# A change to a kernel

A Trainium2 kernel in raw Bass. Each change is traced through the code before it is run; then its result is given, and at the end why.

## The inputs

From the reference program:

~~~python
kernel_name = 'mk_cond_resid_d4_seqx_r8_958dd9'
~~~

The reference program's inputs, by name, type and shape:

~~~text
x: float32 [128, 32, 256]
itok_B_1_198: int32 [128]
itok_Bx257_0_4111: int32 [128, 257]
itok_B_37_3939: int32 [128]
itok_B_0_6: int32 [128]
itok_B_0_7: int32 [128]
fside_8xS_0: float32 [8, 32]
L0_cond_weights: float32 [200, 32, 32]
L1_cond_Wq: float32 [256, 256]
L1_cond_Wk: float32 [128, 256]
L1_cond_Wv: float32 [128, 256]
L1_cond_Wo: float32 [256, 256]
L1_cond_q_norm_scale: float32 [32]
L1_cond_k_norm_scale: float32 [32]
L1_cond_k_blocks: float32 [4112, 4, 16, 32]
L1_cond_v_blocks: float32 [4112, 4, 16, 32]
L2_cond_W: float32 [256, 256]
L2_cond_A: float32 [8, 16, 256]
L2_cond_Bm: float32 [8, 256, 16]
L2_cond_scalings: float32 [8]
L3_cond_weights: float32 [8, 32, 32]
~~~

## The kernel

This version passes the check below. Parts that the changes do not touch are left out, as marked.

~~~python
import numpy as np
import concourse.bass as bass
from concourse import mybir
from contextlib import ExitStack
F32 = mybir.dt.float32
I32 = mybir.dt.int32
ALU = mybir.AluOpType
ACT = mybir.ActivationFunctionType
AX = mybir.AxisListType
P = 128
B, T, D = 128, 32, 256
ROWS = B * T
BPT = P // T
TILES = ROWS // P
G, GSZ, HD = 4, 2, 32
H = G * GSZ
QK = (H + G) * HD
KV = G * HD
BLK = 16
NBLK = 257
CACHE = 4112
WINDOW = 128
SCALE = 256.0 ** -0.5
EPS = 1e-6
THETA = 10000.0
ROW_G = BLK * HD
ROW_B = G * ROW_G
WS = 3
NW = B * WS
RS = 11
RSP = 12
KEYS = RS * BLK
KC = KEYS // 2
PH = 4
PB = B // PH
PROWS = PB * T
UROWS = PROWS // 2
OFFS = WINDOW + BLK - 2
BIG = 1 << 20
NEG = -1.0e30
RANK = 16
NAD = P // RANK
TP = NBLK + 15
LAG = 3
STEPS = PB + LAG + 1
UNIT_AT = PB // 2 + LAG + 2
PIECES = {0: ("y", 0), 1: ("y", 1), 3: ("lo", 0)}
# ... lines 48 to 50 left out
TWO_PI_HI = 6.28125
TWO_PI_LO = float(2 * np.pi - 6.28125)
MAGIC = 12582912.0
PI = float(np.float32(3.1415925))
INV_FREQ = (np.float32(1.0) / np.float32(THETA) ** (np.arange(HD // 2, dtype=np.float32) / np.float32(HD // 2))).astype(np.float32)
def build(nc, a, dbg=None):
    ctx = ExitStack()
    with ctx:
        def sb(name, shape, dt=F32):
            return ctx.enter_context(nc.sbuf_tensor(name, shape, dt))
        def sem(name):
            return ctx.enter_context(nc.semaphore(name))
        def dram(name, shape, dt=F32):
            return nc.dram_tensor(name, shape, dt, kind="Internal").ap()
# ... lines 65 to 76 left out
        merged_k = dram("merged_k", [NW, ROW_B])
        merged_v = dram("merged_v", [NW, ROW_B])
        merged_v_by_head = merged_v.rearrange("n (g e) -> (n g) e", g=G)
        k_slots = dram("k_slots", [2, B * RSP], I32)
        v_slots = dram("v_slots", [2, B * G * RSP], I32)
# ... lines 82 to 97 left out
        gain = sb("gain", [P, H + G, HD])
        mask_wide = sb("mask_wide", [P, KEYS + OFFS])
        mask_at = sb("mask_at", [1, B], I32)
        eps_t = sb("eps_t", [P, 1])
        slot_idx = sb("slot_idx", [P, PH, 2 * 3 + 2 * RSP], I32)
# ... lines 103 to 106 left out
        own_any = sb("own_any", [P, WS * BLK], I32)
# ... lines 108 to 110 left out
        row_new = arena[:, 0:12288].rearrange("p (s e) -> p s e", s=WS * BLK)
        blk_k = arena[:, 12288:18432].rearrange("p (j e) -> p j e", j=WS)
        blk_v = arena[:, 18432:24576].rearrange("p (j e) -> p j e", j=WS)
# ... lines 114 to 156 left out
        r_int = sb("r_int", [P, 2 * RSP + 2 * G * RSP], I32)
        n_idx_bc = sb("n_idx_bc", [P, B], I32)
        ring = sb("ring", [P, 8032])
        def cut(at, n):
            return ring[:, at:at + n]
        PAIR = 2 * P
        xt = [cut(512 * s, 512).rearrange("p (i d) -> p i d", i=2) for s in range(2)]
        w0_bd = [cut(1024 + 256 * s, 256).rearrange("p (i n) -> p i n", i=2) for s in range(2)]
        x1t = [cut(1536 + 512 * s, 512).rearrange("p (c r) -> p c r", c=2) for s in range(2)]
        sq = [cut(2560 + 512 * s, 512) for s in range(2)]
        nrm, gained, rot_c, rot_s = (cut(3584 + 512 * n, 512) for n in range(4))
        kv_o = [cut(5632 + 512 * s, 512).rearrange("p (i n) -> p i n", i=2) for s in range(2)]
        q_o = kv_o
        qt = [cut(6656 + 512 * s, 512).rearrange("p (h r) -> p h r", h=GSZ) for s in range(2)]
        ssum = [cut(7680 + 16 * s, 16) for s in range(2)]
        rstd = [cut(7712 + 16 * s, 16) for s in range(2)]
        rtmp = [cut(7744 + 16 * s, 16) for s in range(2)]
# ... lines 174 to 181 left out
        SR, PR = 2, 4
# ... lines 183 to 198 left out
        bank = [ctx.enter_context(nc.psum_tensor(f"bank{i}", [P, 512], F32)) for i in range(8)]
# ... lines 200 to 207 left out
        S = {n: sem(n) for n in names}
        block = ctx.enter_context(nc.Block())
        PAIRS = TILES // 2
        def rounds(eng, do, last):
            def static(r):
                do(r, r % 2, lambda lo, hi=99: lo <= r < hi)
            for r in range(4):
                static(r)
            with eng.Fori(2, PAIRS // 2) as turn:
                for s in range(2):
                    do(2 * turn + s, s, lambda lo, hi=99: True)
            for r in range(PAIRS, last):
                static(r)
        def phases(eng, do):
            do(0, False, True)
            with eng.Fori(1, PH - 1) as ph:
                do(ph, True, True)
            do(PH - 1, True, False)
        def hold(eng):
            eng.sem_inc(S["held"], 1)
        @block.sync
        def _(sp):
# ... lines 230 to 258 left out
            sp.dma_start(b3_nat[:, :], b3_by_b.rearrange("(i j) d -> i (j d)", j=BPT)).then_inc(S["wgath_back"], 16)
            sp.wait_ge(S["dve_tab"], 1)
            sp.dma_start(writer_keys.rearrange("(b j) -> b j", j=WS), wkey).then_inc(S["keys_out"], 16)
            sp.wait_ge(S["keys_out"], 16)
            sp.dma_start(wkey_bc, writer_keys.rearrange("(o w) -> o w", o=1).broadcast_to([P, NW])).then_inc(S["keys_back"], 16)
            def pair_at(n):
                return bass.ds(n * PAIR if isinstance(n, int) else sp.snap(n * PAIR), PAIR)
            def a1(r, s, on):
                if on(0, PAIRS):
                    here = pair_at(r)
                    if on(2):
                        sp.wait_ge(S["l0_done"], r - 1)
                    hold(sp)
                    sp.dma_start(xt[s], x_rows[here, :].rearrange("(i p) d -> p i d", p=P)
                                 ).then_inc(S[f"xt_in{s}"], 16)
                if on(1, PAIRS + 1):
                    here = pair_at(r - 1)
                    sp.wait_ge(S["x1_ready"], r)
                    hold(sp)
                    sp.dma_start(x1_T.rearrange("c p r -> p c r")[:, :, here], x1t[1 - s]
                                 ).then_inc(S[f"x1_out{1 - s}"], 16)
                if on(3, PAIRS + 3):
                    here = pair_at(r - 3)
                    sp.wait_ge(S["rows_ready"], r - 2)
                    sp.wait_ge(S["v_copied"], r - 2)
                    hold(sp)
                    sp.dma_start(new_rows[here, :].rearrange("(i p) d -> p i d", p=P), kv_o[1 - s]
                                 ).then_inc(S[f"rows_out{1 - s}"], 16)
            rounds(sp, a1, PAIRS + 3)
            sp.wait_ge(S["dve_tab"], 2)
            for n in range(2):
                sp.dma_start(k_slots[n].rearrange("(b e) -> b e", e=RSP), r_int[:, RSP * n:RSP * n + RSP]).then_inc(S["slots_out"], 16)
                sp.dma_start(v_slots[n].rearrange("(b e) -> b e", e=G * RSP),
                             r_int[:, 24 + 48 * n:24 + 48 * n + 48]).then_inc(S["slots_out"], 16)
            sp.wait_ge(S["slots_out"], 64)
            for n in range(2):
                sp.dma_start(slot_idx[:, :, 3 * n:3 * n + 3],
                             k_slots[n].rearrange("(h p u) -> p h u", p=P, u=3)).then_inc(S["slots_back"], 16)
                sp.dma_start(slot_idx[:, :, 6 + RSP * n:6 + RSP * n + RSP],
                             v_slots[n].rearrange("(h p r) -> p h r", p=P, r=RSP)).then_inc(S["slots_back"], 16)
            for s in range(2):
                sp.wait_ge(S[f"x1_out{s}"], 16 * (PAIRS // 2))
            def a2(r, s, on):
                if on(0, PAIRS):
                    here = pair_at(r)
                    if on(2):
                        sp.wait_ge(S["q_done"], r - 1)
                    else:
                        sp.wait_ge(S["kv_done"], PAIRS)
                    hold(sp)
                    sp.dma_start(x1t[s], x1_T.rearrange("c p r -> p c r")[:, :, here]
                                 ).then_inc(S[f"x1_in{s}"], 16)
                if on(3, PAIRS + 3):
                    here = pair_at(r - 3)
                    sp.wait_ge(S["qt_ready"], r - 2)
                    hold(sp)
                    sp.dma_start(q_T.rearrange("h p r -> p h r")[:, :, here], qt[1 - s]
                                 ).then_inc(S[f"qt_out{1 - s}"], 16)
            rounds(sp, a2, PAIRS + 3)
            sp.wait_ge(S["merged_done"], 1)
            sp.dma_start(merged_k.rearrange("(b j) e -> b j e", j=WS), blk_k).then_inc(S["merged_out"], 16)
            sp.wait_ge(S["merged_done"], 2)
            sp.dma_start(merged_v.rearrange("(b j) e -> b j e", j=WS), blk_v).then_inc(S["merged_out"], 16)
            for s in range(2):
                sp.wait_ge(S[f"qt_out{s}"], 16 * (PAIRS // 2))
            def store(ph, i):
                sp.wait_ge(S["l3_moved"], 8 * ph + i + 1)
                sp.dma_start(out_rows[bass.ds(ph * PROWS + i * P, P), :], o_t[i % 2]).then_inc(S[f"out_done{i % 2}"], 16)
            def load_q(ph, half):
                sp.dma_start(qT_ph[:, :, half * UROWS:(half + 1) * UROWS],
                             q_T.rearrange("h p r -> p h r")[:, :, bass.ds(ph * PROWS + half * UROWS, UROWS)]).then_inc(S[f"q_in{half}"], 16)
            def load_x1(ph, half):
                sp.dma_start(xT_ph[:, :, half * UROWS:(half + 1) * UROWS],
                             x1_T.rearrange("c p r -> p c r")[:, :, bass.ds(ph * PROWS + half * UROWS, UROWS)]
                             ).then_inc(S[f"x1_unit{half}"], 16)
# ... lines 334 to 356 left out
        def _(pool):
            g = nc.gpsimd
            steps = [0]
            def link(ins):
                ins.then_inc(S["pool_step"], 1)
                steps[0] += 1
                pool.wait_ge(S["pool_step"], steps[0])
# ... lines 364 to 405 left out
            pool.wait_ge(S["pool_step"], steps[0])
            g.memset(cols[:, 15:16], 0.0).then_inc(S["pool_const"], 1)
            pool.wait_ge(S["wgath_back"], 16 * 9)
            def a1(r, s, on):
                if on(0, PAIRS):
                    if on(2):
                        pool.wait_ge(S["l0_done"], r - 1)
                    for i in range(2):
                        g.tensor_tensor(w0_bd[s][:, i, :].rearrange("p (j d) -> p j d", j=BPT),
                                        w0_all[:, bass.ds(r * 2 + i, 1), :].broadcast_to([P, BPT, T]),
                                        same_b[:, :, None].broadcast_to([P, BPT, T]), op=ALU.mult).then_inc(S["bd0_ready"], 1)
                    pool.wait_ge(S["bd0_ready"], 3 * r + 2)
                    g.tensor_tensor(w0_bd[s], w0_bd[s], ident[:, None, :].broadcast_to([P, 2, P]), op=ALU.add
                                    ).then_inc(S["bd0_ready"], 1)
            rounds(pool, a1, PAIRS)
            pool.wait_ge(S["own_known"], 1)
            for j in range(WS):
                for dst, src in ((blk_k, k_by_block), (blk_v, v_by_block)):
                    g.indirect_dma_start(dst[:, j, :], None, src, bass.IndirectOffsetOnAxis(ap=w_idx[:, j:j + 1], axis=0),
                                         bounds_check=CACHE - 1, oob_is_err=False).then_inc(S["blk_in"], 16)
            g.memset(arena[:, 0:12288], 0.0).then_inc(S["new_zero"], 1)
            pool.wait_ge(S["new_zero"], 1)
            for s in range(2):
                pool.wait_ge(S[f"rows_out{s}"], 16 * (PAIRS // 2))
            for n in range(WS * BLK):
                g.indirect_dma_start(row_new[:, n, :], None, new_rows, bass.IndirectOffsetOnAxis(ap=own_idx[:, n:n + 1], axis=0),
                                     bounds_check=ROWS - 1, oob_is_err=False).then_inc(S["rows_in"], 16)
            pool.wait_ge(S["slots_back"], 64)
            pool.wait_ge(S["merged_out"], 32)
            def gather(n, i):
                done = ("orig_in", "merged_in")[n]
                if i < 3:
                    g.indirect_dma_start(k_raw[:, i].rearrange("p g o d -> p (g o d)"), None, (k_by_block, merged_k)[n],
                                         bass.IndirectOffsetOnAxis(ap=slot_now[:, 3 * n + i:3 * n + i + 1], axis=0),
                                         bounds_check=(CACHE, NW)[n] - 1, oob_is_err=False).then_inc(S[done], 16)
                else:
                    r = i - 3
                    c = 6 + RSP * n + r
                    g.indirect_dma_start(v_raw[:, ROW_G * r:ROW_G * (r + 1)], None, (v_by_head, merged_v_by_head)[n],
                                         bass.IndirectOffsetOnAxis(ap=slot_now[:, c:c + 1], axis=0),
                                         bounds_check=(CACHE, NW)[n] * G - 1, oob_is_err=False).then_inc(S[done], 16)
            NG = 3 + RS
            g.tensor_copy(slot_now[:, :], slot_idx[:, 0, :]).then_inc(S["slots_now"], 1)
            pool.wait_ge(S["slots_now"], 1)
            for n in range(2):
                for i in range(NG):
                    gather(n, i)
                pool.wait_ge(S["orig_in"], 16 * NG)
            def spread_w3(ph, i):
                g.tensor_tensor(w3_bd[i % 4].rearrange("p (j d) -> p j d", j=BPT),
                                w3_all[:, bass.ds(ph * 8 + i, 1), :].broadcast_to([P, BPT, T]),
                                same_b[:, :, None].broadcast_to([P, BPT, T]), op=ALU.mult).then_inc(S["bd3_ready"], 1)
                pool.wait_ge(S["bd3_ready"], 16 * ph + 2 * i + 1)
                g.tensor_tensor(w3_bd[i % 4], w3_bd[i % 4], ident[:, :], op=ALU.add).then_inc(S["bd3_ready"], 1)
            def phase(ph, later, more):
                for b in range(PB + 1):
# ... lines 462 to 509 left out
        NWT = len(wtr)
        @block.tensor
        def _(pe):
# ... lines 513 to 520 left out
            pe.wait_ge(S["wgath_back"], 16 * 9)
            pe.wait_ge(S["wtr_moved"], NWT)
            nc.tensor.transpose(bank[6][:, 0:TILES], b3_nat[:, :], ident[0:TILES, 0:TILES]).then_inc(S["wtr_done"], 1)
            def a1(r, s, on):
                if on(0, PAIRS):
                    if on(2):
                        pe.wait_ge(S["x1_ready"], r - 1)
                    pe.wait_ge(S["bd0_ready"], 3 * r + 3)
                    pe.wait_ge(S[f"xt_in{s}"], 16 + 8 * (r - s))
                    for i in range(2):
                        for c in range(2):
                            last = mm(bank[s][:, c * PAIR + i * P:c * PAIR + i * P + P], xt[s][:, i, c * P:c * P + P],
                                      w0_bd[s][:, i, :], start=True, stop=True)
                    last.then_inc(S["l0_done"], 1)
                if on(1, PAIRS + 1):
                    pe.wait_ge(S["x1_ready"], r)
                    if on(3):
                        pe.wait_ge(S["dve_a"], 6 * (r - 2))
                        pe.wait_ge(S["v_copied"], r - 2)
                    for i in range(2):
                        for c in range(2):
                            last = mm(bank[3 - s][:, i * 256:i * 256 + 256], x1t[1 - s][:, c, i * P:i * P + P],
                                      wqkv[:, c, D:2 * D], start=c == 0, stop=c == 1)
                    last.then_inc(S["kv_done"], 1)
            rounds(pe, a1, PAIRS + 1)
            def a2(r, s, on):
                if on(0, PAIRS):
                    pe.wait_ge(S[f"x1_in{s}"], 16 + 8 * (r - s))
                    if on(2):
                        pe.wait_ge(S["dve_q"], 6 * (r - 1))
                    for i in range(2):
                        for c in range(2):
                            last = mm(bank[4 + s][:, i * 256:i * 256 + 256], x1t[s][:, c, i * P:i * P + P],
                                      wqkv[:, c, 0:D], start=c == 0, stop=c == 1)
                    last.then_inc(S["q_done"], 1)
                if on(2, PAIRS + 2):
                    pe.wait_ge(S["q_ready"], r - 1)
                    if on(4):
                        pe.wait_ge(S["qt_ready"], r - 3)
                    for h in range(GSZ):
                        for i in range(2):
                            last = nc.tensor.transpose(bank[6 + s][:, h * PAIR + i * P:h * PAIR + i * P + P],
                                                       q_o[s][:, i, h * P:h * P + P], ident[:, :])
                    last.then_inc(S["qtr_done"], 1)
            rounds(pe, a2, PAIRS + 2)
            def finish(w, piece, first):
                unit, half = w
                r0 = UROWS * half
                what, q = piece
                if what == "y":
                    if q == 0:
                        pe.wait_ge(S["o_moved"], 2 * unit + 2)
                        if not first:
                            pe.wait_ge(S["lo_moved"], unit)
                            pe.wait_ge(S["x3_moved"], 4 * unit)
                    for h in range(GSZ):
                        last = mm(bank[5 + q][:, :], woT[:, h, q * P:q * P + P], oT_ph[:, h, r0:r0 + UROWS],
                                  start=h == 0, stop=h == GSZ - 1)
                    last.then_inc(S["y_done"], 1)
                elif what == "lo":
                    pe.wait_ge(S["y_moved"], 2 * unit + 2)
                    for c in range(2):
                        last = mm(bank[5][:, :], aT[:, c, :], xT_ph[:, c, r0:r0 + UROWS], start=c == 0, stop=c == 1)
                    last.then_inc(S["lo_done"], 1)
                elif what == "x3":
                    pe.wait_ge(S["lo_moved"], unit + 1)
                    if q or not first:
                        pe.wait_ge(S["x3_moved"], 4 * unit + q)
                    rr = slice(r0 + q * P, r0 + q * P + P)
                    for c in range(2):
                        mm(bank[6][:, 0:D], xT_ph[:, c, rr], wT[:, c, :], start=c == 0, stop=False)
                    mm(bank[6][:, 0:D], low[:, q * P:q * P + P], bT[:, :], start=False, stop=True).then_inc(S["x3_done"], 1)
                else:
                    pe.wait_ge(S["x3_moved"], 4 * unit + q + 1)
                    pe.wait_ge(S["bd3_ready"], 8 * unit + 2 * q + 2)
                    if q or not first:
                        pe.wait_ge(S["l3_moved"], 4 * unit + q)
                    mm(bank[7][:, 0:D], w3_bd[q], x3[q % 2], start=True, stop=True).then_inc(S["l3_done"], 1)
# ... lines 599 to 601 left out
                def v_transposes(count):
                    for n in range(vt[0], vt[0] + count):
                        c, d4 = n // 8, n % 8
                        if n >= 2:
                            pe.wait_ge(S["vtr_moved"], 16 * ph + n - 1)
                        for d in range(4):
                            dd = 4 * d4 + d
                            last = nc.tensor.transpose(bank[2 + n % 2][0:KC, d * P:d * P + P],
                                                       v_raw[:, c * KC * HD + dd:(c + 1) * KC * HD:HD], ident[:, :])
                        last.then_inc(S["vtr_done"], 1)
                    vt[0] += count
# ... lines 613 to 671 left out
        def _(dve):
            v = nc.vector
            steps = [0]
            def link(ins):
                ins.then_inc(S["dve_pre"], 1)
                steps[0] += 1
                dve.wait_ge(S["dve_pre"], steps[0])
# ... lines 679 to 741 left out
            v.tensor_scalar(wkey[:, 2:3], wkey[:, 2:3], -1.0, None, ALU.add).then_inc(S["dve_tab"], 1)
# ... lines 743 to 768 left out
            def normed_heads(ps, heads, rs, gain_t, at, chain, base):
                n = 2 * heads * HD
                v4 = lambda t: t[:, 0:n].rearrange("p (i h d) -> p i h d", i=2, d=HD)
                v.tensor_tensor(v4(nrm), ps, rs.rearrange("p (i h) -> p i h", i=2)[:, :, :, None].broadcast_to([P, 2, heads, HD]),
                                op=ALU.mult).then_inc(S[chain], 1)
                dve.wait_ge(S[chain], base + 2)
                v.tensor_tensor(v4(gained), v4(nrm), gain_t[:, None].broadcast_to([P, 2, heads, HD]), op=ALU.mult
                                ).then_inc(S[chain], 1)
                dve.wait_ge(S[chain], base + 3)
                v.tensor_tensor(v4(rot_c), v4(gained), cos2[:, at, :][:, :, None, :].broadcast_to([P, 2, heads, HD]),
                                op=ALU.mult).then_inc(S[chain], 1)
                for half in range(2):
                    o, m = half * 16, 16 - half * 16
                    v.tensor_tensor(v4(rot_s)[:, :, :, o:o + 16], v4(gained)[:, :, :, m:m + 16],
                                    sin2[:, at, o:o + 16][:, :, None, :].broadcast_to([P, 2, heads, 16]), op=ALU.mult
                                    ).then_inc(S[chain], 1)
            dve.wait_ge(S["act_pre"], 4)
            def a1(r, s, on):
                if on(1, PAIRS + 1):
                    dve.wait_ge(S["sq_done"], r)
                    v.reduce_sum(ssum[1 - s][:, 0:2 * G], sq[1 - s][:, 0:2 * KV].rearrange("p (h d) -> p h d", d=HD), axis=AX.X
                                 ).then_inc(S["ms_done"], 1)
                if on(2, PAIRS + 2):
                    base = 6 * (r - 2)
                    dve.wait_ge(S["sqrt_done"], r - 1)
                    if on(3):
                        dve.wait_ge(S["rows_ready"], r - 2)
                    v.reciprocal(rstd[s][:, 0:2 * G], rtmp[s][:, 0:2 * G]).then_inc(S["dve_a"], 1)
                    dve.wait_ge(S["dve_a"], base + 1)
                    normed_heads(bank[2 + s][:, :].rearrange("p (i h d) -> p i h d", i=2, d=HD)[:, :, 0:G, :], G, rstd[s][:, 0:2 * G],
                                 gain[:, H:H + G, :], bass.ds((r - 2) * 2, 2), "dve_a", base)
                    dve.wait_ge(S["dve_a"], base + 6)
                    if on(4):
                        dve.wait_ge(S[f"rows_out{s}"], 8 * (r - 2 - s))
                    v.tensor_tensor(kv_o[s][:, :, 0:KV], rot_c[:, 0:2 * KV].rearrange("p (i n) -> p i n", i=2),
                                    rot_s[:, 0:2 * KV].rearrange("p (i n) -> p i n", i=2), op=ALU.add).then_inc(S["rows_ready"], 1)
            rounds(dve, a1, PAIRS + 2)
            for r in range(RSP):
# ... lines 807 to 812 left out
            for n, t in enumerate((r_a, r_b)):
                link(v.tensor_copy(r_int[:, RSP * n:RSP * n + RSP].rearrange("p (q u) -> p q u", u=3),
                                   t.rearrange("p (u q) -> p q u", u=3)))
                for g in range(G):
                    link(v.tensor_scalar(r_int[:, 24 + 48 * n + RSP * g:24 + 48 * n + RSP * g + RSP], t, float(G), float(g),
                                         ALU.mult, ALU.add))
            v.engine_nop().then_inc(S["dve_tab"], 1)
            def a2(r, s, on):
                if on(0, PAIRS):
                    dve.wait_ge(S["qsq_done"], r + 1)
                    v.reduce_sum(ssum[s][:, 0:2 * H], sq[s].rearrange("p (h d) -> p h d", d=HD), axis=AX.X
                                 ).then_inc(S["qms_done"], 1)
                if on(1, PAIRS + 1):
                    t, base = 1 - s, 6 * (r - 1)
                    dve.wait_ge(S["qsqrt_done"], r)
                    if on(2):
                        dve.wait_ge(S["q_ready"], r - 1)
                    else:
                        dve.wait_ge(S["rows_ready"], PAIRS)
                    v.reciprocal(rstd[t], rtmp[t]).then_inc(S["dve_q"], 1)
                    dve.wait_ge(S["dve_q"], base + 1)
                    normed_heads(bank[4 + t][:, :].rearrange("p (i h d) -> p i h d", i=2, d=HD), H, rstd[t],
                                 gain[:, 0:H, :], bass.ds((r - 1) * 2, 2), "dve_q", base)
                    dve.wait_ge(S["dve_q"], base + 6)
                    if on(3):
                        dve.wait_ge(S["qtr_done"], r - 2)
                    elif on(1, 2):
                        for n in range(2):
                            dve.wait_ge(S[f"rows_out{n}"], 16 * (PAIRS // 2))
                    v.tensor_tensor(q_o[t].rearrange("p i n -> p (i n)"), rot_c, rot_s, op=ALU.add).then_inc(S["q_ready"], 1)
            rounds(dve, a2, PAIRS + 1)
            dve.wait_ge(S["blk_in"], 16 * 6)
            dve.wait_ge(S["rows_in"], 16 * WS * BLK)
            for kv, blk in enumerate((blk_k, blk_v)):
                for j in range(WS):
                    out = blk[:, j, :].rearrange("p (g o d) -> p g o d", g=G, o=BLK)
                    data = row_new[:, j * BLK:(j + 1) * BLK, kv * KV:(kv + 1) * KV].rearrange("p o (g d) -> p g o d", g=G)
                    for g in range(G):
                        link(v.copy_predicated(out[:, g], own_any[:, j * BLK:(j + 1) * BLK, None].broadcast_to([P, BLK, HD]), data[:, g]))
                v.engine_nop().then_inc(S["merged_done"], 1)
            def finish(w, piece, first):
                unit, half, batch0, turn = w
                r0 = UROWS * half
                what, q = piece
                if what == "y":
                    dve.wait_ge(S[f"x1_unit{half}"], 16 * turn)
                    dve.wait_ge(S["y_done"], 2 * unit + q + 1)
                    v.tensor_tensor(xT_ph[:, q, r0:r0 + UROWS], bank[5 + q][:, :], xT_ph[:, q, r0:r0 + UROWS],
                                    op=ALU.add).then_inc(S["y_moved"], 1)
                elif what == "lo":
                    dve.wait_ge(S["lo_done"], unit + 1)
                    if not first:
                        dve.wait_ge(S["x3_done"], 4 * unit)
                    v.tensor_tensor(low[:, :].rearrange("p (b t) -> p b t", t=T),
                                    bank[5][:, :].rearrange("p (b t) -> p b t", t=T),
                                    adapt[:, bass.ds(batch0, 16)][:, :, None].broadcast_to([P, 16, T]),
                                    op=ALU.mult).then_inc(S["lo_moved"], 1)
            def phase(ph, later, more):
                def expand(q4):
                    if q4 % 4 == 0:
                        dve.wait_ge(S[f"q_in{q4 // 4}"], 16 * (ph + 1))
                    if q4 >= 2:
                        dve.wait_ge(S["s_done"], ph * PB + BPT * (q4 - 1))
                    for g in range(G):
                        last = v.tensor_scalar(
                            q_bd[q4 % 2][:, :, g, :].rearrange("p b (h t) -> p b h t", h=GSZ),
                            qT_ph[:, :, P * q4:P * q4 + P].rearrange("p h (b t) -> p b h t", b=BPT),
                            head_scale[:, g:g + 1], None, ALU.mult)
                    last.then_inc(S["qbd_ready"], 1)
# ... lines 882 to 952 left out
        def _(act):
            s_ = nc.scalar
            act.wait_ge(S["angles_ready"], 2)
            s_.activation(sin2[:, :, 0:16], turn_b, ACT.Sin, scale=-1.0).then_inc(S["act_pre"], 1)
            s_.activation(sin2[:, :, 16:32], turn_b, ACT.Sin).then_inc(S["act_pre"], 1)
            for half in range(2):
                s_.activation(cos2[:, :, 16 * half:16 * half + 16], turn_c, ACT.Sin).then_inc(S["act_pre"], 1)
            def a1(r, s, on):
                t = 1 - s
                if on(0, PAIRS):
                    act.wait_ge(S["l0_done"], r + 1)
                    if on(2):
                        act.wait_ge(S["kv_done"], r - 1)
                        act.wait_ge(S[f"x1_out{s}"], 8 * (r - s))
                    s_.activation(x1t[s].rearrange("p c r -> p (c r)"), bank[s][:, :], ACT.Copy).then_inc(S["x1_ready"], 1)
                if on(1, PAIRS + 1):
                    act.wait_ge(S["kv_done"], r)
                    if on(3):
                        act.wait_ge(S["ms_done"], r - 2)
                    ps = bank[2 + t][:, :].rearrange("p (i n) -> p i n", i=2)
                    s_.activation(sq[t][:, 0:2 * KV].rearrange("p (i n) -> p i n", i=2), ps[:, :, 0:KV], ACT.Square
                                  ).then_inc(S["sq_done"], 1)
                    if on(3):
                        act.wait_ge(S[f"rows_out{t}"], 8 * (r - 1 - t))
                    s_.activation(kv_o[t][:, :, KV:2 * KV], ps[:, :, KV:2 * KV], ACT.Copy).then_inc(S["v_copied"], 1)
                    act.wait_ge(S["ms_done"], r)
                    if on(3):
                        act.wait_ge(S["dve_a"], 6 * (r - 2))
                    s_.activation(rtmp[t][:, 0:2 * G], ssum[t][:, 0:2 * G], ACT.Sqrt, scale=1.0 / HD, bias=eps_t[:, 0:1]
                                  ).then_inc(S["sqrt_done"], 1)
            rounds(act, a1, PAIRS + 1)
            def a2(r, s, on):
                if on(0, PAIRS):
                    act.wait_ge(S["q_done"], r + 1)
                    if on(2):
                        act.wait_ge(S["qms_done"], r - 1)
                    else:
                        act.wait_ge(S["ms_done"], PAIRS)
                    s_.activation(sq[s], bank[4 + s][:, :], ACT.Square).then_inc(S["qsq_done"], 1)
                    act.wait_ge(S["qms_done"], r + 1)
                    if on(2):
                        act.wait_ge(S["dve_q"], 6 * (r - 1))
                    else:
                        act.wait_ge(S["dve_a"], 6 * PAIRS)
                    s_.activation(rtmp[s], ssum[s], ACT.Sqrt, scale=1.0 / HD, bias=eps_t[:, 0:1]).then_inc(S["qsqrt_done"], 1)
                if on(2, PAIRS + 2):
                    act.wait_ge(S["qtr_done"], r - 1)
                    if on(4):
                        act.wait_ge(S[f"qt_out{s}"], 8 * (r - 2 - s))
                    s_.activation(qt[s].rearrange("p h r -> p (h r)"), bank[6 + s][:, :], ACT.Copy).then_inc(S["qt_ready"], 1)
            rounds(act, a2, PAIRS + 2)
            def finish(w, piece, first):
                unit, q0 = w
                what, q = piece
                if what == "x3":
                    act.wait_ge(S["x3_done"], 4 * unit + q + 1)
                    if q > 1 or not first:
                        act.wait_ge(S["l3_done"], 4 * unit + q - 1)
                    s_.activation(x3[q % 2], bank[6][:, 0:D], ACT.Copy).then_inc(S["x3_moved"], 1)
                elif what == "l3":
                    act.wait_ge(S["l3_done"], 4 * unit + q + 1)
                    if q > 1 or not first:
                        act.wait_ge(S[f"out_done{q % 2}"], 32 * unit + 16 * (q // 2))
                    s_.activation(o_t[q % 2], bank[7][:, 0:D], ACT.Identity, bias=b3_all[:, bass.ds(q0 + q, 1)]
                                  ).then_inc(S["l3_moved"], 1)
# ... lines 1018 to 1051 left out
_INS = ["x", "itok_B_1_198", "itok_Bx257_0_4111", "itok_B_37_3939", "itok_B_0_6", "itok_B_0_7", "fside_8xS_0",
# ... lines 1053 to 1055 left out
def kernel(**inputs):
# ... lines 1057 to 1062 left out
    for name in _INS:
        arr = _np.ascontiguousarray(inputs[name])
        arrays[f"in_{name}"] = arr
        aps[name] = nc.dram_tensor(f"in_{name}", arr.shape, _mybir.dt.from_np(arr.dtype), kind="ExternalInput").ap()
    aps["out"] = nc.dram_tensor("out", (B, T, D), _mybir.dt.float32, kind="ExternalOutput").ap()
# ... lines 1068 to 1071 left out
~~~

## The check

Each version is built for the chip and then run in the instruction-level simulator with its race detector on. The run must end, and the outputs must be finite and agree with the reference within bounds. A version can fail by a data race, a semaphore race, a deadlock, NaN or inf, wrong values, a read of memory that it has not written, or a refusal by the build. The simulator fills memory that was never written with NaN and refuses most reads of bytes that still belong to an earlier tile.

## Change 1, to the kernel above

~~~diff
--- before.py
+++ after.py
@@ -208,15 +208,18 @@
         S = {n: sem(n) for n in names}
         block = ctx.enter_context(nc.Block())
         PAIRS = TILES // 2
-        def rounds(eng, do, last):
+        SPLIT = PAIRS - 4
+        def rounds(eng, do, last, between=None):
             def static(r):
-                do(r, r % 2, lambda lo, hi=99: lo <= r < hi)
+                do(r, r % 4, lambda lo, hi=99: lo <= r < hi)
             for r in range(4):
                 static(r)
-            with eng.Fori(2, PAIRS // 2) as turn:
-                for s in range(2):
-                    do(2 * turn + s, s, lambda lo, hi=99: True)
-            for r in range(PAIRS, last):
+            with eng.Fori(1, SPLIT // 4) as turn:
+                for s in range(4):
+                    do(4 * turn + s, s, lambda lo, hi=99: True)
+            if between:
+                between()
+            for r in range(SPLIT, last):
                 static(r)
         def phases(eng, do):
             do(0, False, True)
@@ -263,7 +266,8 @@
             sp.dma_start(wkey_bc, writer_keys.rearrange("(o w) -> o w", o=1).broadcast_to([P, NW])).then_inc(S["keys_back"], 16)
             def pair_at(n):
                 return bass.ds(n * PAIR if isinstance(n, int) else sp.snap(n * PAIR), PAIR)
-            def a1(r, s, on):
+            def a1(r, s4, on):
+                s = s4 % 2
                 if on(0, PAIRS):
                     here = pair_at(r)
                     if on(2):
@@ -285,20 +289,10 @@
                     sp.dma_start(new_rows[here, :].rearrange("(i p) d -> p i d", p=P), kv_o[1 - s]
                                  ).then_inc(S[f"rows_out{1 - s}"], 16)
             rounds(sp, a1, PAIRS + 3)
-            sp.wait_ge(S["dve_tab"], 2)
-            for n in range(2):
-                sp.dma_start(k_slots[n].rearrange("(b e) -> b e", e=RSP), r_int[:, RSP * n:RSP * n + RSP]).then_inc(S["slots_out"], 16)
-                sp.dma_start(v_slots[n].rearrange("(b e) -> b e", e=G * RSP),
-                             r_int[:, 24 + 48 * n:24 + 48 * n + 48]).then_inc(S["slots_out"], 16)
-            sp.wait_ge(S["slots_out"], 64)
-            for n in range(2):
-                sp.dma_start(slot_idx[:, :, 3 * n:3 * n + 3],
-                             k_slots[n].rearrange("(h p u) -> p h u", p=P, u=3)).then_inc(S["slots_back"], 16)
-                sp.dma_start(slot_idx[:, :, 6 + RSP * n:6 + RSP * n + RSP],
-                             v_slots[n].rearrange("(h p r) -> p h r", p=P, r=RSP)).then_inc(S["slots_back"], 16)
             for s in range(2):
                 sp.wait_ge(S[f"x1_out{s}"], 16 * (PAIRS // 2))
-            def a2(r, s, on):
+            def a2(r, s4, on):
+                s = s4 % 2
                 if on(0, PAIRS):
                     here = pair_at(r)
                     if on(2):
@@ -315,10 +309,6 @@
                     sp.dma_start(q_T.rearrange("h p r -> p h r")[:, :, here], qt[1 - s]
                                  ).then_inc(S[f"qt_out{1 - s}"], 16)
             rounds(sp, a2, PAIRS + 3)
-            sp.wait_ge(S["merged_done"], 1)
-            sp.dma_start(merged_k.rearrange("(b j) e -> b j e", j=WS), blk_k).then_inc(S["merged_out"], 16)
-            sp.wait_ge(S["merged_done"], 2)
-            sp.dma_start(merged_v.rearrange("(b j) e -> b j e", j=WS), blk_v).then_inc(S["merged_out"], 16)
             for s in range(2):
                 sp.wait_ge(S[f"qt_out{s}"], 16 * (PAIRS // 2))
             def store(ph, i):
@@ -406,7 +396,8 @@
             pool.wait_ge(S["pool_step"], steps[0])
             g.memset(cols[:, 15:16], 0.0).then_inc(S["pool_const"], 1)
             pool.wait_ge(S["wgath_back"], 16 * 9)
-            def a1(r, s, on):
+            def a1(r, s4, on):
+                s = s4 % 2
                 if on(0, PAIRS):
                     if on(2):
                         pool.wait_ge(S["l0_done"], r - 1)
@@ -430,8 +421,21 @@
             for n in range(WS * BLK):
                 g.indirect_dma_start(row_new[:, n, :], None, new_rows, bass.IndirectOffsetOnAxis(ap=own_idx[:, n:n + 1], axis=0),
                                      bounds_check=ROWS - 1, oob_is_err=False).then_inc(S["rows_in"], 16)
+            pool.wait_ge(S["dve_tab"], 2)
+            for n in range(2):
+                pool.dma_start(k_slots[n].rearrange("(b e) -> b e", e=RSP), r_int[:, RSP * n:RSP * n + RSP]).then_inc(S["slots_out"], 16)
+                pool.dma_start(v_slots[n].rearrange("(b e) -> b e", e=G * RSP),
+                             r_int[:, 24 + 48 * n:24 + 48 * n + 48]).then_inc(S["slots_out"], 16)
+            pool.wait_ge(S["slots_out"], 64)
+            for n in range(2):
+                pool.dma_start(slot_idx[:, :, 3 * n:3 * n + 3],
+                             k_slots[n].rearrange("(h p u) -> p h u", p=P, u=3)).then_inc(S["slots_back"], 16)
+                pool.dma_start(slot_idx[:, :, 6 + RSP * n:6 + RSP * n + RSP],
+                             v_slots[n].rearrange("(h p r) -> p h r", p=P, r=RSP)).then_inc(S["slots_back"], 16)
+            for n, (dst, blk) in enumerate(((merged_k, blk_k), (merged_v, blk_v))):
+                pool.wait_ge(S["merged_done"], n + 1)
+                pool.dma_start(dst.rearrange("(b j) e -> b j e", j=WS), blk).then_inc(S["merged_out"], 16)
             pool.wait_ge(S["slots_back"], 64)
-            pool.wait_ge(S["merged_out"], 32)
             def gather(n, i):
                 done = ("orig_in", "merged_in")[n]
                 if i < 3:
@@ -447,10 +451,13 @@
             NG = 3 + RS
             g.tensor_copy(slot_now[:, :], slot_idx[:, 0, :]).then_inc(S["slots_now"], 1)
             pool.wait_ge(S["slots_now"], 1)
-            for n in range(2):
-                for i in range(NG):
-                    gather(n, i)
-                pool.wait_ge(S["orig_in"], 16 * NG)
+            for i in range(NG):
+                gather(0, i)
+            pool.wait_ge(S["orig_in"], 16 * NG)
+            pool.wait_ge(S["merged_out"], 32)
+            for i in range(NG):
+                gather(1, i)
+            pool.wait_ge(S["qtr_done"], PAIRS)
             def spread_w3(ph, i):
                 g.tensor_tensor(w3_bd[i % 4].rearrange("p (j d) -> p j d", j=BPT),
                                 w3_all[:, bass.ds(ph * 8 + i, 1), :].broadcast_to([P, BPT, T]),
@@ -521,7 +528,8 @@
             pe.wait_ge(S["wgath_back"], 16 * 9)
             pe.wait_ge(S["wtr_moved"], NWT)
             nc.tensor.transpose(bank[6][:, 0:TILES], b3_nat[:, :], ident[0:TILES, 0:TILES]).then_inc(S["wtr_done"], 1)
-            def a1(r, s, on):
+            def a1(r, s4, on):
+                s = s4 % 2
                 if on(0, PAIRS):
                     if on(2):
                         pe.wait_ge(S["x1_ready"], r - 1)
@@ -534,23 +542,27 @@
                     last.then_inc(S["l0_done"], 1)
                 if on(1, PAIRS + 1):
                     pe.wait_ge(S["x1_ready"], r)
-                    if on(3):
-                        pe.wait_ge(S["dve_a"], 6 * (r - 2))
-                        pe.wait_ge(S["v_copied"], r - 2)
+                    if on(4):
+                        pe.wait_ge(S["dve_a"], 6 * (r - 4) + 1)
+                        pe.wait_ge(S["v_copied"], r - 3)
                     for i in range(2):
                         for c in range(2):
-                            last = mm(bank[3 - s][:, i * 256:i * 256 + 256], x1t[1 - s][:, c, i * P:i * P + P],
+                            last = mm(bank[2 + (s4 - 1) % 4][:, i * 256:i * 256 + 256], x1t[1 - s][:, c, i * P:i * P + P],
                                       wqkv[:, c, D:2 * D], start=c == 0, stop=c == 1)
                     last.then_inc(S["kv_done"], 1)
             rounds(pe, a1, PAIRS + 1)
-            def a2(r, s, on):
+            def a2(r, s4, on):
+                s = s4 % 2
                 if on(0, PAIRS):
                     pe.wait_ge(S[f"x1_in{s}"], 16 + 8 * (r - s))
-                    if on(2):
-                        pe.wait_ge(S["dve_q"], 6 * (r - 1))
+                    if on(4):
+                        pe.wait_ge(S["dve_q"], 6 * (r - 4) + 2)
+                    else:
+                        pe.wait_ge(S["dve_a"], 6 * (PAIRS - 4 + r) + 2)
+                        pe.wait_ge(S["v_copied"], PAIRS - 3 + r)
                     for i in range(2):
                         for c in range(2):
-                            last = mm(bank[4 + s][:, i * 256:i * 256 + 256], x1t[s][:, c, i * P:i * P + P],
+                            last = mm(bank[2 + s4][:, i * 256:i * 256 + 256], x1t[s][:, c, i * P:i * P + P],
                                       wqkv[:, c, 0:D], start=c == 0, stop=c == 1)
                     last.then_inc(S["q_done"], 1)
                 if on(2, PAIRS + 2):
@@ -783,7 +795,8 @@
                                     sin2[:, at, o:o + 16][:, :, None, :].broadcast_to([P, 2, heads, 16]), op=ALU.mult
                                     ).then_inc(S[chain], 1)
             dve.wait_ge(S["act_pre"], 4)
-            def a1(r, s, on):
+            def a1(r, s4, on):
+                s = s4 % 2
                 if on(1, PAIRS + 1):
                     dve.wait_ge(S["sq_done"], r)
                     v.reduce_sum(ssum[1 - s][:, 0:2 * G], sq[1 - s][:, 0:2 * KV].rearrange("p (h d) -> p h d", d=HD), axis=AX.X
@@ -795,7 +808,7 @@
                         dve.wait_ge(S["rows_ready"], r - 2)
                     v.reciprocal(rstd[s][:, 0:2 * G], rtmp[s][:, 0:2 * G]).then_inc(S["dve_a"], 1)
                     dve.wait_ge(S["dve_a"], base + 1)
-                    normed_heads(bank[2 + s][:, :].rearrange("p (i h d) -> p i h d", i=2, d=HD)[:, :, 0:G, :], G, rstd[s][:, 0:2 * G],
+                    normed_heads(bank[2 + (s4 - 2) % 4][:, :].rearrange("p (i h d) -> p i h d", i=2, d=HD)[:, :, 0:G, :], G, rstd[s][:, 0:2 * G],
                                  gain[:, H:H + G, :], bass.ds((r - 2) * 2, 2), "dve_a", base)
                     dve.wait_ge(S["dve_a"], base + 6)
                     if on(4):
@@ -817,39 +830,41 @@
                     link(v.tensor_scalar(r_int[:, 24 + 48 * n + RSP * g:24 + 48 * n + RSP * g + RSP], t, float(G), float(g),
                                          ALU.mult, ALU.add))
             v.engine_nop().then_inc(S["dve_tab"], 1)
-            def a2(r, s, on):
-                if on(0, PAIRS):
-                    dve.wait_ge(S["qsq_done"], r + 1)
-                    v.reduce_sum(ssum[s][:, 0:2 * H], sq[s].rearrange("p (h d) -> p h d", d=HD), axis=AX.X
+            def a2(r, s4, on):
+                s = s4 % 2
+                if on(1, PAIRS + 1):
+                    dve.wait_ge(S["qsq_done"], r)
+                    v.reduce_sum(ssum[1 - s][:, 0:2 * H], sq[1 - s].rearrange("p (h d) -> p h d", d=HD), axis=AX.X
                                  ).then_inc(S["qms_done"], 1)
-                if on(1, PAIRS + 1):
-                    t, base = 1 - s, 6 * (r - 1)
-                    dve.wait_ge(S["qsqrt_done"], r)
-                    if on(2):
-                        dve.wait_ge(S["q_ready"], r - 1)
+                if on(2, PAIRS + 2):
+                    base = 6 * (r - 2)
+                    dve.wait_ge(S["qsqrt_done"], r - 1)
+                    if on(3):
+                        dve.wait_ge(S["q_ready"], r - 2)
                     else:
                         dve.wait_ge(S["rows_ready"], PAIRS)
-                    v.reciprocal(rstd[t], rtmp[t]).then_inc(S["dve_q"], 1)
+                    v.reciprocal(rstd[s], rtmp[s]).then_inc(S["dve_q"], 1)
                     dve.wait_ge(S["dve_q"], base + 1)
-                    normed_heads(bank[4 + t][:, :].rearrange("p (i h d) -> p i h d", i=2, d=HD), H, rstd[t],
-                                 gain[:, 0:H, :], bass.ds((r - 1) * 2, 2), "dve_q", base)
+                    normed_heads(bank[2 + (s4 - 2) % 4][:, :].rearrange("p (i h d) -> p i h d", i=2, d=HD), H, rstd[s],
+                                 gain[:, 0:H, :], bass.ds((r - 2) * 2, 2), "dve_q", base)
                     dve.wait_ge(S["dve_q"], base + 6)
-                    if on(3):
-                        dve.wait_ge(S["qtr_done"], r - 2)
-                    elif on(1, 2):
+                    if on(4):
+                        dve.wait_ge(S["qtr_done"], r - 3)
+                    elif on(2, 3):
                         for n in range(2):
                             dve.wait_ge(S[f"rows_out{n}"], 16 * (PAIRS // 2))
-                    v.tensor_tensor(q_o[t].rearrange("p i n -> p (i n)"), rot_c, rot_s, op=ALU.add).then_inc(S["q_ready"], 1)
-            rounds(dve, a2, PAIRS + 1)
-            dve.wait_ge(S["blk_in"], 16 * 6)
-            dve.wait_ge(S["rows_in"], 16 * WS * BLK)
-            for kv, blk in enumerate((blk_k, blk_v)):
-                for j in range(WS):
-                    out = blk[:, j, :].rearrange("p (g o d) -> p g o d", g=G, o=BLK)
-                    data = row_new[:, j * BLK:(j + 1) * BLK, kv * KV:(kv + 1) * KV].rearrange("p o (g d) -> p g o d", g=G)
-                    for g in range(G):
-                        link(v.copy_predicated(out[:, g], own_any[:, j * BLK:(j + 1) * BLK, None].broadcast_to([P, BLK, HD]), data[:, g]))
-                v.engine_nop().then_inc(S["merged_done"], 1)
+                    v.tensor_tensor(q_o[s].rearrange("p i n -> p (i n)"), rot_c, rot_s, op=ALU.add).then_inc(S["q_ready"], 1)
+            def merge():
+                dve.wait_ge(S["blk_in"], 16 * 6)
+                dve.wait_ge(S["rows_in"], 16 * WS * BLK)
+                for kv, blk in enumerate((blk_k, blk_v)):
+                    for j in range(WS):
+                        out = blk[:, j, :].rearrange("p (g o d) -> p g o d", g=G, o=BLK)
+                        data = row_new[:, j * BLK:(j + 1) * BLK, kv * KV:(kv + 1) * KV].rearrange("p o (g d) -> p g o d", g=G)
+                        for g in range(G):
+                            link(v.copy_predicated(out[:, g], own_any[:, j * BLK:(j + 1) * BLK, None].broadcast_to([P, BLK, HD]), data[:, g]))
+                    v.engine_nop().then_inc(S["merged_done"], 1)
+            rounds(dve, a2, PAIRS + 2, merge)
             def finish(w, piece, first):
                 unit, half, batch0, turn = w
                 r0 = UROWS * half
@@ -957,8 +972,18 @@
             s_.activation(sin2[:, :, 16:32], turn_b, ACT.Sin).then_inc(S["act_pre"], 1)
             for half in range(2):
                 s_.activation(cos2[:, :, 16 * half:16 * half + 16], turn_c, ACT.Sin).then_inc(S["act_pre"], 1)
-            def a1(r, s, on):
-                t = 1 - s
+            def a1(r, s4, on):
+                s = s4 % 2
+                if on(2, PAIRS + 2):
+                    ps = bank[2 + (s4 - 2) % 4][:, :].rearrange("p (i n) -> p i n", i=2)
+                    if on(4):
+                        act.wait_ge(S[f"rows_out{s}"], 8 * (r - 2 - s))
+                    s_.activation(kv_o[s][:, :, KV:2 * KV], ps[:, :, KV:2 * KV], ACT.Copy).then_inc(S["v_copied"], 1)
+                    act.wait_ge(S["ms_done"], r - 1)
+                    if on(4):
+                        act.wait_ge(S["dve_a"], 6 * (r - 4) + 1)
+                    s_.activation(rtmp[s][:, 0:2 * G], ssum[s][:, 0:2 * G], ACT.Sqrt, scale=1.0 / HD, bias=eps_t[:, 0:1]
+                                  ).then_inc(S["sqrt_done"], 1)
                 if on(0, PAIRS):
                     act.wait_ge(S["l0_done"], r + 1)
                     if on(2):
@@ -969,32 +994,26 @@
                     act.wait_ge(S["kv_done"], r)
                     if on(3):
                         act.wait_ge(S["ms_done"], r - 2)
-                    ps = bank[2 + t][:, :].rearrange("p (i n) -> p i n", i=2)
-                    s_.activation(sq[t][:, 0:2 * KV].rearrange("p (i n) -> p i n", i=2), ps[:, :, 0:KV], ACT.Square
+                    ps = bank[2 + (s4 - 1) % 4][:, :].rearrange("p (i n) -> p i n", i=2)
+                    s_.activation(sq[1 - s][:, 0:2 * KV].rearrange("p (i n) -> p i n", i=2), ps[:, :, 0:KV], ACT.Square
                                   ).then_inc(S["sq_done"], 1)
-                    if on(3):
-                        act.wait_ge(S[f"rows_out{t}"], 8 * (r - 1 - t))
-                    s_.activation(kv_o[t][:, :, KV:2 * KV], ps[:, :, KV:2 * KV], ACT.Copy).then_inc(S["v_copied"], 1)
-                    act.wait_ge(S["ms_done"], r)
-                    if on(3):
-                        act.wait_ge(S["dve_a"], 6 * (r - 2))
-                    s_.activation(rtmp[t][:, 0:2 * G], ssum[t][:, 0:2 * G], ACT.Sqrt, scale=1.0 / HD, bias=eps_t[:, 0:1]
-                                  ).then_inc(S["sqrt_done"], 1)
-            rounds(act, a1, PAIRS + 1)
-            def a2(r, s, on):
+            rounds(act, a1, PAIRS + 2)
+            def a2(r, s4, on):
+                s = s4 % 2
+                if on(2, PAIRS + 2):
+                    act.wait_ge(S["qms_done"], r - 1)
+                    if on(4):
+                        act.wait_ge(S["dve_q"], 6 * (r - 4) + 1)
+                    else:
+                        act.wait_ge(S["dve_a"], 6 * PAIRS)
+                    s_.activation(rtmp[s], ssum[s], ACT.Sqrt, scale=1.0 / HD, bias=eps_t[:, 0:1]).then_inc(S["qsqrt_done"], 1)
                 if on(0, PAIRS):
                     act.wait_ge(S["q_done"], r + 1)
                     if on(2):
                         act.wait_ge(S["qms_done"], r - 1)
                     else:
                         act.wait_ge(S["ms_done"], PAIRS)
-                    s_.activation(sq[s], bank[4 + s][:, :], ACT.Square).then_inc(S["qsq_done"], 1)
-                    act.wait_ge(S["qms_done"], r + 1)
-                    if on(2):
-                        act.wait_ge(S["dve_q"], 6 * (r - 1))
-                    else:
-                        act.wait_ge(S["dve_a"], 6 * PAIRS)
-                    s_.activation(rtmp[s], ssum[s], ACT.Sqrt, scale=1.0 / HD, bias=eps_t[:, 0:1]).then_inc(S["qsqrt_done"], 1)
+                    s_.activation(sq[s], bank[2 + s4][:, :], ACT.Square).then_inc(S["qsq_done"], 1)
                 if on(2, PAIRS + 2):
                     act.wait_ge(S["qtr_done"], r - 1)
                     if on(4):
~~~

### Trace

1. Hunks in order.
- `rounds`: slot argument becomes r % 4, loop `Fori(1, 3)` covers r = 4..11, `between` runs before static r = 12..last-1. PAIRS = 16, SPLIT = 12.
- SP `a1`/`a2`: `s = s4 % 2`; the slot-table DMAs (`dve_tab`, `slots_out`, `slots_back`) and merged stores (`merged_done`, `merged_out`) leave SP.
- Pool: receives those DMAs; `merged_out` wait moves between the gather sets; new wait `qtr_done >= 16`.
- PE `a1`: kv pair p = r-1 goes to `bank[2 + p % 4]`, waits `dve_a`, `v_copied` changed. PE `a2`: q pair r goes to `bank[2 + r % 4]`.
- DVE `a1`: reads `bank[2 + (r-2) % 4]`. DVE `a2`: one round later; `merge` runs after round 11.
- ACT `a1`: V copy and Sqrt for pair r-2 move to the top of the round; Square reads `bank[2 + (r-1) % 4]`. ACT `a2`: Sqrt for pair r-2 at the top, Square reads `bank[2 + s4]`.

2. The loop body treats every `on` as true for r = 4..11. All lower bounds are at most 4, and the upper bounds are 16 or more, apart from `on(2, 3)`, which is an `elif` behind `on(4)`. Loop structure is consistent.

3. Counts: pair p's reciprocal makes `dve_a` 6p+1, the PSUM read in `normed_heads` (`v.tensor_tensor(v4(nrm), ps, ...)`) 6p+2, the last `rot_s` 6p+6. `v_copied`, `sq_done`, `sqrt_done` reach p+1 at pair p.

4. PE `a1` reuse of a bank. Round r writes pair r-1 over pair r-5. Needed: `dve_a >= 6(r-5)+2`, `v_copied >= r-4`. The waits `6 * (r - 4) + 1` and `r - 3` cover pair r-4's reciprocal and V copy, more than needed. At r = 5: bank 2, waits `dve_a >= 7`, `v_copied >= 2`; pair 0's read was count 2, and the DVE waited on it with `base + 2`. ACT's Square of pair r-5 is behind `ms_done`, hence behind `dve_a`. Can these waits be met? V copy of pair r-4 is in ACT round r-2, which needs only earlier PE rounds. r = 16 needs `dve_a >= 73`, `v_copied >= 13`, both reachable. Closed.

5. Is the bank written before ACT's V copy reads it? The new block has no `kv_done` wait. In round r it reads pair r-2, and ACT round r-1 executed `act.wait_ge(S["kv_done"], r)` with value r-1, which is pair r-2's matmuls. At r = 2: round 1 waited `kv_done >= 1`; r = 17: round 16 waited `kv_done >= 16`. That earlier wait orders it.

6. Is `kv_o[s]` free for the V copy? r = 4, s = 0: `rows_out0 >= 16`, pair 0's store. r = 5, s = 1: `rows_out1 >= 16`, pair 1's. r = 17: 8·14 = 112, seven stores, pair 13. Correct. SP stores pair r-3 after `rows_ready` and `v_copied >= r-2`, matching.

7. Do ACT and DVE touch one kv bank together? DVE reads pair p's bank after `sqrt_done >= p+1`. On ACT the V copy of pair p precedes the Sqrt of pair p; the Trainium skill, "PSUM — Partial Sum Buffer", states that the ScalarE queue is strict FIFO, and the copy is ACT's last read of that bank. The Square in the same round reads pair p+1's bank, a different one. No collision follows.

8. `rtmp[s]` in ACT `a1`: Sqrt of pair r-2 overwrites what the reciprocal of pair r-4 read; `dve_a >= 6 * (r - 4) + 1` is exactly that count. It reads `ssum[s]` after `ms_done >= r-1`. Both close.

9. `ssum` reuse in `a1`. DVE round r writes `ssum[1 - s]` for pair r-1 after `dve.wait_ge(S["sq_done"], r)`; the previous reader is the Sqrt of pair r-3, in ACT round r-1. DVE round r-1 ran `dve.wait_ge(S["sqrt_done"], r - 1)` with value r-2, which is pair r-3's Sqrt. For r = 3, round 2 waited `sqrt_done >= 1`. Ordered. The same argument holds inside `a2` with `qsqrt_done`. Across stages: DVE `a2` round 1 writes `ssum[0]`, after DVE `a1` round 17 waited `sqrt_done >= 16`.

10. `sq` reuse: `a1` Square of pair r-1 waits `ms_done >= r-2` (pair r-3 reduced). `a2` Square of pair r waits `qms_done >= r-1` (pair r-2 reduced, DVE round r-1); r = 0, 1 wait `ms_done >= 16`. All match.

11. PE `a2` banks. r = 0: bank 2, last kv user pair 12, needs `dve_a >= 74`, `v_copied >= 13`: the code gives 6·12+2 = 74 and 13. r = 3: bank 5, pair 15: 92 and 16, both reachable (`dve_a` ends at 96). r ≥ 4: `dve_q >= 6(r-4)+2` is pair r-4's PSUM read. ACT's Square of that pair precedes it through `qms_done`, `qsqrt_done`. Banks 6, 7 are unchanged.

12. `x1t[s]` in SP `a2`: loads wait `kv_done >= 16` and both `x1_out` at 128; unchanged and sufficient.

13. Deadlock in `a2`? PE round r needs `q_ready >= r-1` (DVE round r), which needs `qsq_done >= r` (ACT round r-1), `qsqrt_done >= r-1` (top of ACT round r, needing `qms_done >= r-1` from DVE round r-1) and `qtr_done >= r-3` (PE round r-2). ACT round r then needs `q_done >= r+1`, issued by PE before its `q_ready` wait, and `qtr_done >= r-1`. No cycle. `q_o[s]` for pair r-2 waits on pair r-4's transposes; pairs 0 and 1 sit behind `rows_out` at 128 each.

14. `merge` after DVE round 11 waits on `blk_in` 96 and `rows_in` 768. Pool issues the `rows_in` gathers after `rows_out` reaches 128 and the `blk_in` gathers before that wait, both independent of `a2`. Pool then waits `dve_tab >= 2`, raised before DVE `a2`, then `merged_done`. No cycle. `link` counts stay in program order because `merge` is outside the loop. `row_new`, `blk_k`, `blk_v` lie in `arena`, away from `ring`.

15. Pool DMAs: `slots_out` and `slots_back` are waited at the full 64, `merged_out` at 32. `orig_in >= 224` still separates the gather sets. The Trainium skill, "DMA: Bandwidth & Descriptors", allows plain copies from GpSimd; dtypes match. Each `blk` store follows its `merged_done`.

16. Removed ordering: SP's `merged_done` waits also held back `load_q`/`load_x1`. SP now proceeds after `qt_out` at 128, which follows DVE round 17 and so `merge`, but not the completion of the `blk_k`/`blk_v` stores. Pool's first gathers into `k_raw`, `v_raw` may now run during `a2` and before `merged_out`. Whether `k_raw`, `v_raw`, `qT_ph`, `xT_ph` alias `blk_*` or `ring` lies in the left-out allocation and `phase` lines; this step stays open. The new `qtr_done >= 16` wait precedes `spread_w3`.

17. The printed waits on banks 2..5, `kv_o`, `rtmp`, `ssum` and `sq` all close with exact or stronger counts. The riskiest visible access is the V copy of `bank[2 + (s4 - 2) % 4]` with no wait of its own, closed by the previous round's `act.wait_ge(S["kv_done"], r)`. The remaining risk is aliasing in unseen lines. The forecast is a pass.

Verdict before the run: it passes the check (chance of passing: 60 in 100).

### Result

The version passed the check.

## Why change 1 passed

A near version failed with a data race:

~~~text
PsumBankConflict: PSUM bank conflict (core 0): DVE READ(bank2) and the earlier Activation READ(bank2) both use PSUM bank 2, partitions 0-31, and nothing orders them: the earlier instruction is Activation instruction #11 and engine DVE is only synchronized with Activation instructions through #10.
Prior Instruction I-9306 : ACT Activation out=[dt.float32@ring_set+5760:[[8032, 128], [256, 2], [1, 128]]] in=[dt.float32@bank2_set+128:[[512, 128], [256, 2], [1, 128]], 0, 1, 0] func=ActivationFunctionType.Copy  update:S[v_copied]++1
[cut]
~~~

From that version to this one:

~~~diff
--- before.py
+++ after.py
@@ -976,4 +976,8 @@
                 s = s4 % 2
                 if on(2, PAIRS + 2):
+                    ps = bank[2 + (s4 - 2) % 4][:, :].rearrange("p (i n) -> p i n", i=2)
+                    if on(4):
+                        act.wait_ge(S[f"rows_out{s}"], 8 * (r - 2 - s))
+                    s_.activation(kv_o[s][:, :, KV:2 * KV], ps[:, :, KV:2 * KV], ACT.Copy).then_inc(S["v_copied"], 1)
                     act.wait_ge(S["ms_done"], r - 1)
                     if on(4):
@@ -994,9 +998,4 @@
                     s_.activation(sq[1 - s][:, 0:2 * KV].rearrange("p (i n) -> p i n", i=2), ps[:, :, 0:KV], ACT.Square
                                   ).then_inc(S["sq_done"], 1)
-                if on(2, PAIRS + 2):
-                    ps = bank[2 + (s4 - 2) % 4][:, :].rearrange("p (i n) -> p i n", i=2)
-                    if on(4):
-                        act.wait_ge(S[f"rows_out{s}"], 8 * (r - 2 - s))
-                    s_.activation(kv_o[s][:, :, KV:2 * KV], ps[:, :, KV:2 * KV], ACT.Copy).then_inc(S["v_copied"], 1)
             rounds(act, a1, PAIRS + 2)
             def a2(r, s4, on):
~~~

The fragile place is the kv bank `bank[2 + (s4 - 2) % 4]`. ACT (the V copy) and DVE (`normed_heads`) now read it in the same round r, for pair r-2. The Trainium skill, "PSUM — Partial Sum Buffer", states the deciding rule: two engines on one bank and quadrant at once collide, reads against reads included, even at disjoint columns. The message applies the same rule.

Before that read in round r, DVE waits on ACT for pair r-1's Square (`sq_done` at r, up to round 16) and for pair r-2's Sqrt, with `dve.wait_ge(S["sqrt_done"], r - 1)`. Here the copy into `kv_o[s][:, :, KV:2 * KV]` is issued before the Sqrt that raises `sqrt_done`, and that page gives ScalarE a strict FIFO queue. The wait therefore covers the copy too. The original kernel was protected the same way, with the copy ahead of the Sqrt.

The near version put the copy at the end of the round, after both the Sqrt and the Square, so neither wait covers it. Its message names I-9306, the Copy that updates `v_copied`. It reads `bank2` at +128 into `ring` at +5760 = 5632 + 128, the V half of `kv_o[0]`. It is Activation #11, while DVE is synchronized only through #10. The DVE read is likely the first multiply of `normed_heads` for pair 0, in round 2. The diff moves only that copy. This version on the chip: not run.

The trace in hindsight. Step 7 decided it: the V copy ahead of the Sqrt is the ordering the near version lost. Step 17 ranked the missing `kv_done` wait as riskiest instead; the near run faults the ACT and DVE reads of bank 2.

Step 6's count at r = 17 holds when recounted: with s = 1 it is 8·(17-2-1) = 112, the seven stores of the odd pairs 1 to 13.

Step 16 rested on left-out allocation and `phase` lines; the pass settles that aliasing doubt for the simulator only.

To carry over. When a pipeline is re-staged so that ScalarE and VectorE read the same PSUM bank and quadrant in one round, and a wait by VectorE is to order its read after ScalarE's, check that ScalarE's last read of that bank is, or is issued before, the ScalarE compute instruction whose semaphore VectorE waits on; two reads of disjoint columns there still collide if nothing orders them.
